# Vector-engine schedule of the second FFN slot: where the routing weights are normalised relative to the activation products and low parts

A Trainium2 kernel in raw Bass, reviewed for correctness before it was run.

## The reference

~~~python
import numpy as np
import jax
import jax.numpy as jnp
def _softmax(x, axis=-1):
    return jax.nn.softmax(x, axis=axis)
def _gelu(x):
    return jax.nn.gelu(x, approximate=True)
def _silu(x):
    return jax.nn.silu(x)
def _sigmoid(x):
    return jax.nn.sigmoid(x)
def _layernorm(x, axis=-1, eps=1e-05):
    m = jnp.mean(x, axis=axis, keepdims=True)
    v = jnp.var(x, axis=axis, keepdims=True)
    return (x - m) / jnp.sqrt(v + eps)
def _scatter_add(tgt, idx, src, axis=0):
    return tgt.at[idx].add(src)
def _segment_sum(src, seg, n):
    return jax.ops.segment_sum(src, seg, n)
kernel_name = 'mk_macaron_d1_jaxref_r8_9a9d88'
def setup_inputs(seed: int=0):
    np.random.seed(seed)
    _w = jnp.asarray
    def _L0_attn_setup():
        import jax, jax.numpy as jnp
        import numpy as np
        B, T, C = (2, 256, 256)
        NH, NKV, HD = (16, 8, 32)
        SOFTCAP = 50.0
        ROPE_BASE = 10000.0
        def _rotate_half(x):
            x1, x2 = (x[..., :x.shape[-1] // 2], x[..., x.shape[-1] // 2:])
            return jnp.concatenate((-x2, x1), axis=-1)
        def _rope_cos_sin(t, head_dim, dtype):
            inv_freq = 1.0 / ROPE_BASE ** (jnp.arange(0, head_dim, 2, dtype=jnp.int32).astype(jnp.float32) / head_dim)
            pos = jnp.arange(t, dtype=jnp.float32)
            freqs = pos[:, None] * inv_freq[None, :]
            emb = jnp.concatenate((freqs, freqs), axis=-1)
            return (jnp.cos(emb).astype(dtype)[None, None], jnp.sin(emb).astype(dtype)[None, None])
        key = jax.random.key(seed)
        ks = jax.random.split(key, 5)
        s = 0.02
        return {'X': jax.random.normal(ks[0], (B, T, C), dtype=jnp.float32), 'Wq': jax.random.normal(ks[1], (C, NH * HD), dtype=jnp.float32) * s, 'Wk': jax.random.normal(ks[2], (C, NKV * HD), dtype=jnp.float32) * s, 'Wv': jax.random.normal(ks[3], (C, NKV * HD), dtype=jnp.float32) * s, 'Wo': jax.random.normal(ks[4], (NH * HD, C), dtype=jnp.float32) * s}
    _L0_attn_in = _L0_attn_setup()
    def _L0_ffn_setup():
        import jax, jax.numpy as jnp
        import numpy as np
        B, S, H = (2, 256, 256)
        E, K, F = (32, 4, 176)
        FS = 704
        EPS = 1e-06
        CAP = 128
        key = jax.random.key(seed)
        ks = jax.random.split(key, 10)
        s = 0.02
        return {'hidden_states': jax.random.normal(ks[0], (B, S, H), jnp.float32), 'w_norm': 1.0 + 0.02 * jax.random.normal(ks[1], (H,), jnp.float32), 'w_router': s * jax.random.normal(ks[2], (H, E), jnp.float32), 'w_gate': s * jax.random.normal(ks[3], (E, H, F), jnp.float32), 'w_up': s * jax.random.normal(ks[4], (E, H, F), jnp.float32), 'w_down': s * jax.random.normal(ks[5], (E, F, H), jnp.float32), 'sw_gate': s * jax.random.normal(ks[6], (H, FS), jnp.float32), 'sw_up': s * jax.random.normal(ks[7], (H, FS), jnp.float32), 'sw_down': s * jax.random.normal(ks[8], (FS, H), jnp.float32), 'w_shared_gate': s * jax.random.normal(ks[9], (H, 1), jnp.float32)}
    _L0_ffn_in = _L0_ffn_setup()
    _d = {'L0_attn_X': _L0_attn_in['X'], 'L0_attn_Wq': _L0_attn_in['Wq'], 'L0_attn_Wk': _L0_attn_in['Wk'], 'L0_attn_Wv': _L0_attn_in['Wv'], 'L0_attn_Wo': _L0_attn_in['Wo'], 'L0_ffn_w_norm': _L0_ffn_in['w_norm'], 'L0_ffn_w_router': _L0_ffn_in['w_router'], 'L0_ffn_w_gate': _L0_ffn_in['w_gate'], 'L0_ffn_w_up': _L0_ffn_in['w_up'], 'L0_ffn_w_down': _L0_ffn_in['w_down'], 'L0_ffn_sw_gate': _L0_ffn_in['sw_gate'], 'L0_ffn_sw_up': _L0_ffn_in['sw_up'], 'L0_ffn_sw_down': _L0_ffn_in['sw_down'], 'L0_ffn_w_shared_gate': _L0_ffn_in['w_shared_gate']}
    _x0 = _d['L0_attn_X']
    _d['L0_attn_X'] = jax.random.normal(jax.random.fold_in(jax.random.key(seed), 1), (16, 256, 256), dtype=_x0.dtype)
    del _x0
    return _d
def reference(L0_attn_X, L0_attn_Wq, L0_attn_Wk, L0_attn_Wv, L0_attn_Wo, L0_ffn_w_norm, L0_ffn_w_router, L0_ffn_w_gate, L0_ffn_w_up, L0_ffn_w_down, L0_ffn_sw_gate, L0_ffn_sw_up, L0_ffn_sw_down, L0_ffn_w_shared_gate):
    def _L0_attn_ref(X, Wq, Wk, Wv, Wo):
        import jax, jax.numpy as jnp
        import numpy as np
        B, T, C = (2, 256, 256)
        NH, NKV, HD = (16, 8, 32)
        SOFTCAP = 50.0
        ROPE_BASE = 10000.0
        def _rotate_half(x):
            x1, x2 = (x[..., :x.shape[-1] // 2], x[..., x.shape[-1] // 2:])
            return jnp.concatenate((-x2, x1), axis=-1)
        def _rope_cos_sin(t, head_dim, dtype):
            inv_freq = 1.0 / ROPE_BASE ** (jnp.arange(0, head_dim, 2, dtype=jnp.int32).astype(jnp.float32) / head_dim)
            pos = jnp.arange(t, dtype=jnp.float32)
            freqs = pos[:, None] * inv_freq[None, :]
            emb = jnp.concatenate((freqs, freqs), axis=-1)
            return (jnp.cos(emb).astype(dtype)[None, None], jnp.sin(emb).astype(dtype)[None, None])
        b, t, c = X.shape
        n_rep = NH // NKV
        q = (X @ Wq).reshape(b, t, NH, HD).transpose(0, 2, 1, 3)
        k = (X @ Wk).reshape(b, t, NKV, HD).transpose(0, 2, 1, 3)
        v = (X @ Wv).reshape(b, t, NKV, HD).transpose(0, 2, 1, 3)
        cos, sin = _rope_cos_sin(t, HD, X.dtype)
        q = q * cos + _rotate_half(q) * sin
        k = k * cos + _rotate_half(k) * sin
        k = jnp.repeat(k, n_rep, axis=1)
        v = jnp.repeat(v, n_rep, axis=1)
        scale = 256.0 ** (-0.5)
        att = jnp.einsum('bhqd,bhkd->bhqk', q, k) * scale
        att = SOFTCAP * jnp.tanh(att / SOFTCAP)
        causal = jnp.tril(jnp.ones((t, t), dtype=bool))
        att = jnp.where(causal[None, None], att, -jnp.inf)
        att = jax.nn.softmax(att, axis=-1)
        y = jnp.einsum('bhqk,bhkd->bhqd', att, v)
        y = y.transpose(0, 2, 1, 3).reshape(b, t, NH * HD)
        return y @ Wo
    def _L0_ffn_ref(hidden_states, w_norm, w_router, w_gate, w_up, w_down, sw_gate, sw_up, sw_down, w_shared_gate):
        import jax, jax.numpy as jnp
        import numpy as np
        B, S, H = (2, 256, 256)
        E, K, F = (32, 4, 176)
        FS = 704
        EPS = 1e-06
        CAP = 128
        inp = hidden_states
        xf = inp.astype(jnp.float32)
        var = jnp.mean(xf * xf, axis=-1, keepdims=True)
        x = (w_norm * (xf * jax.lax.rsqrt(var + EPS))).astype(inp.dtype)
        Bq, Sq, Hq = x.shape
        x = x.reshape(-1, Hq)
        T = Bq * Sq
        logits = x @ w_router
        probs = jax.nn.softmax(logits.astype(jnp.float32), axis=-1)
        w_topk, sel = jax.lax.top_k(probs, K)
        w_topk = w_topk.astype(x.dtype)
        flat_e = sel.reshape(-1)
        order = jnp.argsort(flat_e)
        sorted_e = flat_e[order]
        counts = jnp.zeros((E,), jnp.int32).at[flat_e].add(1)
        starts = jnp.cumsum(counts) - counts
        pos = jnp.arange(T * K) - starts[sorted_e]
        tok = order // K
        valid = pos < CAP
        dest = jnp.where(valid, pos, CAP)
        buf = jnp.zeros((E, CAP + 1, Hq), x.dtype).at[sorted_e, dest].set(x[tok])
        buf = buf[:, :CAP]
        g = jnp.einsum('ech,ehf->ecf', buf, w_gate)
        u = jnp.einsum('ech,ehf->ecf', buf, w_up)
        y = jnp.einsum('ecf,efh->ech', jax.nn.silu(g) * u, w_down)
        wv = w_topk.reshape(-1)[order] * valid.astype(x.dtype)
        gath = y[sorted_e, jnp.minimum(pos, CAP - 1)]
        out = jnp.zeros((T, Hq), x.dtype).at[tok].add(gath * wv[:, None])
        sh = jax.nn.silu(x @ sw_gate) * (x @ sw_up) @ sw_down
        sh = jax.nn.sigmoid(x @ w_shared_gate) * sh
        out = out + sh
        return inp + out.reshape(Bq, Sq, Hq)
    x = L0_attn_X
    x = x + 0.5 * _L0_ffn_ref(_layernorm(x, axis=-1), L0_ffn_w_norm, L0_ffn_w_router, L0_ffn_w_gate, L0_ffn_w_up, L0_ffn_w_down, L0_ffn_sw_gate, L0_ffn_sw_up, L0_ffn_sw_down, L0_ffn_w_shared_gate)
    x = x + _L0_attn_ref(_layernorm(x, axis=-1), L0_attn_Wq, L0_attn_Wk, L0_attn_Wv, L0_attn_Wo)
    x = x + 0.5 * _L0_ffn_ref(_layernorm(x, axis=-1), L0_ffn_w_norm, L0_ffn_w_router, L0_ffn_w_gate, L0_ffn_w_up, L0_ffn_w_down, L0_ffn_sw_gate, L0_ffn_sw_up, L0_ffn_sw_down, L0_ffn_w_shared_gate)
    return x
_drawn_inputs = setup_inputs
def setup_inputs(seed=0):
    import zlib
    import numpy as np
    out = dict(_drawn_inputs(seed))
    spreads = {}
    factors = {'L0_attn_Wq': 8.0,
     'L0_attn_Wk': 8.0,
     'L0_attn_Wv': 3.769,
     'L0_attn_Wo': 3.772,
     'L0_ffn_w_norm': 8.0,
     'L0_ffn_w_router': 8.0,
     'L0_ffn_w_gate': 8.0,
     'L0_ffn_w_up': 8.0,
     'L0_ffn_w_down': 8.0,
     'L0_ffn_sw_gate': 6.956,
     'L0_ffn_sw_up': 6.87,
     'L0_ffn_sw_down': 6.856,
     'L0_ffn_w_shared_gate': 8.0}
    for name, (base, spread) in spreads.items():
        noise = np.random.default_rng([zlib.crc32(name.encode()), seed]).standard_normal(out[name].shape)
        drawn = base * np.exp(spread * noise) if base else spread * noise
        out[name] = jnp.asarray(drawn.astype(out[name].dtype))
    for name, factor in factors.items():
        out[name] = (out[name] * factor).astype(out[name].dtype)
    return out
~~~

## The kernel before

This version passed the check below.

Parts that the change does not touch are left out, as marked.

~~~python
from contextlib import ExitStack
import numpy as np
import concourse.bass as bass
from concourse import mybir
P = 128
F32 = mybir.dt.float32
F32R = mybir.dt.float32r
BF16 = mybir.dt.bfloat16
I32 = mybir.dt.int32
U32 = mybir.dt.uint32
ALU = mybir.AluOpType
ACT = mybir.ActivationFunctionType
AX = mybir.AxisListType
SEQS, SEQ, C = 16, 256, 256
T = SEQS * SEQ
KC = C // P
HEADS, KV_HEADS, HD = 16, 8, 32
REP = HEADS // KV_HEADS
E, TOPK, FE = 32, 4, 176
FS = 704
CAP = 128
LN_EPS, RMS_EPS = 1e-5, 1e-6
BLK = 512
NB = T // BLK
TJ = BLK // P
MT = 6
LAST = FS - 5 * P
GU = 2 * MT - 1
RW = E + 2
PAD = P
UNDERFLOW = -104.0
SOFTCAP = 50.0
QK_SCALE = 256.0 ** -0.5
FD = FE // 2
HELD_W = 4
HELD_ROWS = 6
HELD_Y = 4
HELD_X = 4
ZW = C + E
HELD_F = 3
STORES = (2,) * (HELD_X - 1) + (TJ, 1)
LAST_ORDER = (2, 3, 0, 1)
TILES = T // P
WARM = 36
# ... lines 45 to 318 left out
def ffn(nc, m, tag, acc, front, ins, attention_next=False):
    ctx = ExitStack()
    with ctx:
        def sb(name, shape, dt, scope=ctx):
            return scope.enter_context(nc.sbuf_tensor(f"{name}_{tag}", shape, dt))
        def psum(name, shape):
            return ctx.enter_context(nc.psum_tensor(f"{name}_{tag}", shape, F32))
        signals = []
        begun = {}
        def sem(name, total=0):
            if name not in m.shared:
                m.shared[name] = (nc.alloc_semaphore(name=name), total)
# ... lines 331 to 340 left out
        ROUTES = ((0, 1, 2), (2, 3, 4), (4, 5, 6), (6, 7, None))
        MERGED = 4
        LEAD = 18
        HALVES, THIRDS = 2, 3
        PIECES = GU * HALVES + TJ * THIRDS
        LAST_PIECE = (NB - MERGED) * PIECES
        COMBINED = NB - 1
        SPLITS_FROM = LEAD + 5 * E // 2
        COMBINE_AT = [LAST_PIECE - 12, LAST_PIECE - 9, LAST_PIECE - 7]
# ... lines 350 to 548 left out
        def on_sync(sp, before, following):
# ... lines 550 to 592 left out
            def slot(b, f, r, s):
                if s is not None:
                    load_x(s + 1)
                store_counts(f)
                store_probs(f)
                if b > 0:
                    store_base(b + 3)
                if s is not None:
                    if s + 2 < NB:
                        load_x(s + 2)
                    store_z(s)
                store_counts(r)
                if r == NB - 1:
                    load_ranks()
                if s is not None and s + 1 < NB:
                    store_z(s + 1)
                store_probs(r)
# ... lines 610 to 716 left out
        def on_tensor(pe, before, following):
# ... lines 718 to 790 left out
            def slot(b, f, r, s):
# ... lines 792 to 802 left out
                for c in range(6, GU):
                    chunk(b, c)
                    if c == (GU - 3 if s is None else GU - 1) and b > 0:
                        count(r)
                if s is not None:
                    turn(s)
                down_block(b)
                if b == 0:
                    count(r)
                if s is not None:
                    router(s)
            def slot_behind(f, r, s):
# ... lines 815 to 923 left out
        def on_scalar(act, before, following):
# ... lines 925 to 971 left out
            def slot(b, f, r, s):
# ... lines 973 to 981 left out
                a_hi_part(b, 2)
                if s is not None:
                    make_z(s)
                silu_of(b, 4)
# ... lines 986 to 988 left out
                a_hi_part(b, 5)
                if s is not None:
                    x_hi_parts(s)
                exponentials(r)
                if s is not None:
                    if s + 1 < NB:
                        make_z(s + 1)
# ... lines 996 to 1024 left out
            def followup(p):
# ... lines 1026 to 1029 left out
                if 1 <= p <= LAST_PIECE:
                    b, i = piece_of(p - 1)
                    mt = product_at(i)
                    if mt is not None:
                        a_hi_part(b, mt)
            def silu_expert(e):
                reached(act, gu_done, e + 1)
                at_least(act, prod_done, e - 1)
                nc.scalar.activation(silu_e[:, e % 2, :], gu_ps[:, 0, :], ACT.Silu).then_inc(silu_done, 1)
            def scale(e):
                reached(act, y_ready, e + 1)
                at_least(act, added, 16 * (e - HELD_Y + 1))
                nc.scalar.activation(y[:, e % HELD_Y, :], y_ps, ACT.Copy,
                                     scale=gathered_rows[:, e % HELD_ROWS, C + e:C + e + 1]).then_inc(y_scaled, 1)
            if before:
                slot_behind(*ROUTES[0])
            else:
                begin.on_scalar(act)
                make_z(0)
                weights.high_gate_up(act, 0, 1)
                x_hi_parts(0)
                weights.high_gate_up(act, 1, 4)
                take_logits(0)
                make_z(1)
                weights.high_gate_up(act, 4, 6)
                first_slot(*ROUTES[0])
            for b in range(1, MERGED):
                slot(b, *ROUTES[b])
            for p in range(0, LEAD):
                followup(p)
            for e in range(E):
                silu_expert(e)
                for p in pieces_beside(e):
                    followup(p)
                scale(e)
            for p in range(behind_experts, LAST_PIECE + 1):
                followup(p)
                n = p - SPLITS_FROM
                if attention_weights and 0 <= n < len(attention_weights.splits):
                    attention_weights.high_part(act, n)
                if following:
                    following.scalar_beside(act, LAST_PIECE - p)
        def on_vector(dve, before, following):
            def step(ins_, apart=False):
                front.step(dve, ins_, apart)
            def statistics(r):
                if r < NB:
                    front.statistics(dve, r)
            def top_experts(r):
                reached(dve, logits_ready, r + 1)
                at_least(dve, exps_ready, 2 * r)
                dve.tensor_scalar(gate_in[:], logits[:, :, E], -88.0, None, ALU.max)
                step(dve.reduce_max(row_max[:], logits[:, :, 0:E], AX.X))
                step(dve.tensor_tensor(d[:], logits[:, :, 0:E], row_max[:].unsqueeze(2).to_broadcast([P, TJ, E]),
                                       ALU.subtract))
                dve.tensor_scalar(d[:], d[:], UNDERFLOW, None, ALU.max).then_inc(top_ready, 1)
                reached(dve, top_ready, r + 1)
                for j in range(TJ):
                    ins_ = dve.max(top[:, j, :], d[:, j, :])
                step(ins_, apart=True)
                for j in range(TJ):
                    ins_ = dve.max_index(top_at[:, j, :], top[:, j, :], d[:, j, :])
                step(ins_)
                at_least(dve, pos_ready, r)
                step(dve.tensor_copy(top_f[:].rearrange("p k j -> p j k"), top_at[:, :, 0:TOPK]))
                dve.tensor_tensor(
                    chosen[:], m.iota_e[:].unsqueeze(1).to_broadcast([P, TJ * TOPK, E]),
                    top_f[:].rearrange("p k j -> p (k j)").unsqueeze(2).to_broadcast([P, TJ * TOPK, E]),
                    ALU.is_equal).then_inc(chosen_ready, 1)
            def weigh(r):
                reached(dve, exps_ready, 2 * (r + 1))
                at_least(dve, probs_stored[r % 2], 16 * (r // 2))
                step(dve.reduce_sum(total[:], exps[:], AX.X))
                step(dve.reciprocal(inv_total[:], total[:]))
                dve.scalar_tensor_tensor(out=probs[:, r % 2], in0=exps[:], scalar=0.5,
                                         in1=inv_total[:].unsqueeze(2).to_broadcast([P, TJ, E]), op0=ALU.mult,
                                         op1=ALU.mult).then_inc(probs_ready, 1)
                step(dve.tensor_scalar(gate_den[:], exp_gate[:], 2.0, 2.0, ALU.mult, ALU.add))
                step(dve.reciprocal(half_gate[:, r, :], gate_den[:]))
            def take_counts(r):
                reached(dve, pos_ready, r + 1)
                at_least(dve, counts_stored[r % 2], 16 * (r // 2))
                dve.tensor_copy(counts[:, r % 2, :], upto).then_inc(counted, 1)
            def list_stepped(ins_, n):
                ins_.then_inc(list_step, 1)
                reached(dve, list_step, n)
            def list_bounds():
                slots_ = m.slot_f[:].unsqueeze(1).to_broadcast([P, E8, P])
                reached(dve, starts_ready, 1)
                dve.tensor_scalar(start[:], starts, float(P), None, ALU.min)
                list_stepped(dve.tensor_tensor(end[:], starts, rank[:, :, P - 1], ALU.add), 1)
                dve.tensor_tensor(in_tile[:], slots_, start[:].unsqueeze(2).to_broadcast([P, E8, P]), ALU.is_ge)
                dve.tensor_tensor(to_end[:], slots_, end[:].unsqueeze(2).to_broadcast([P, E8, P]), ALU.is_lt
                                  ).then_inc(list_step, 1)
            def list_inside():
                reached(dve, list_step, 2)
                dve.tensor_tensor(in_tile[:], in_tile[:], to_end[:], ALU.mult)
            def list_tiles():
                list_stepped(dve.tensor_tensor(rank[:], rank[:], start[:].unsqueeze(2).to_broadcast([P, E8, P]), ALU.add), 3)
                dve.tensor_copy(rank[:, :, P - 1], m.tile_f[:].to_broadcast([P, E8])).then_inc(in_tile_ready, 1)
            def list_experts(r):
                s = r % 2
                done = 3 + 2 * r
                reached(dve, listed_ready, r + 1)
                dve.tensor_scalar(below[:, s], listed(r)[:, :, 0:P - 1], m.part_f[:, 0:1], None, ALU.is_le)
                list_stepped(dve.tensor_scalar(absent[:, s], listed(r)[:, :, P - 1], 0.0, m.pad_f[:, 0:1], ALU.is_equal,
                                               ALU.mult), done + 1)
                with nc.allow_low_precision(reason="counts up to 127"):
                    dve.tensor_reduce(local[:, s], below[:, s], AX.X, ALU.add)
                list_stepped(dve.scalar_tensor_tensor(out=token[:, s], in0=listed(r)[:, :, P - 1], scalar=float(P),
                                                      in1=absent[:, s], op0=ALU.mult, op1=ALU.add), done + 2)
                dve.scalar_tensor_tensor(out=slots[:, r * 4:(r + 1) * 4], in0=token[:, s], scalar=-float(P),
                                         in1=local[:, s], op0=ALU.add, op1=ALU.add).then_inc(lists_ready, 1)
            def product(b, mt):
                reached(dve, silu_ready, b * MT + mt + 1)
                reached(dve, gu_ready, b * GU + min(2 * mt + 2, GU))
                at_least(dve, a_hi_ready, b * MT + mt - 1)
                at_least(dve, a_lo_ready, b * MT + mt - 1)
                if mt < MT - 1:
                    dve.tensor_tensor(act_gu[:, mt % 2, :], silu[:, mt % 2, :], gu_bank(b, 2 * mt + 1)[:],
                                      ALU.mult).then_inc(prod_ready, 1)
                else:
                    dve.tensor_tensor(act_gu[0:LAST, mt % 2, :], silu[LAST:P, mt % 2, :], gu_bank(b, 2 * mt)[LAST:P, :],
                                      ALU.mult).then_inc(prod_ready, 1)
            def a_lo_part(b, mt):
                reached(dve, a_hi_ready, b * MT + mt + 1)
                if mt < MT - 1:
                    dve.tensor_tensor(a_lo[:, mt, :], act_gu[:, mt % 2, :], a_hi[:, mt, :].bitcast(F32),
                                      ALU.subtract).then_inc(a_lo_ready, 1)
                else:
                    dve.tensor_tensor(a_hi[LAST:P, mt, :], act_gu[0:LAST, mt % 2, :], a_hi[0:LAST, mt, :].bitcast(F32),
                                      ALU.subtract).then_inc(a_lo_ready, 1)
            def outputs(b, half):
                h = held(b)
                if b < NB - 1:
                    reached(dve, down_ready, 2 * b + half + 1)
                if b < MERGED:
                    reached(dve, base_ready, TJ * (b + 1))
                else:
                    reached(dve, base_stored, 16 * (NB - MERGED))
                if b == NB - 1:
                    reached(dve, reloaded[b - MERGED], 16)
                for j in (2 * half, 2 * half + 1):
                    if b == NB - 1:
                        reached(dve, down_ready, 2 * b + LAST_ORDER.index(j) + 1)
                    if b < MERGED or b == NB - 1:
                        under = base[h] if b < MERGED else back[b - MERGED]
                        dve.scalar_tensor_tensor(out=base[h][:, j, :], in0=down_bank(b, j), scalar=half_gate[:, b, j:j + 1],
                                                 in1=under[:, j, :], op0=ALU.mult, op1=ALU.add).then_inc(out_ready, 1)
                    else:
                        dve.tensor_scalar(base[h][:, j, :], down_bank(b, j), half_gate[:, b, j:j + 1], None,
                                          ALU.mult).then_inc(out_ready, 1)
            def combine(b):
                reached(dve, reloaded[b - MERGED], 16)
                dve.tensor_tensor(base[held(b)], base[held(b)], back[b - MERGED], ALU.add).then_inc(combined, 1)
            def first_slot(f, r, s):
                top_experts(f)
                x_lo_parts(r)
                product(0, 0)
                weights.low_gate_up(dve, 4, 8)
                take_counts(f)
                product(0, 1)
                statistics(s)
                a_lo_part(0, 0)
                product(0, 2)
                weights.low_gate_up(dve, 8, 2 * MT)
                a_lo_part(0, 1)
                product(0, 3)
                weights.low_down(dve)
                a_lo_part(0, 2)
                product(0, 4)
                a_lo_part(0, 3)
                a_lo_part(0, 4)
                product(0, 5)
                a_lo_part(0, 5)
                x_lo_parts(s)
                weigh(f)
                top_experts(r)
                statistics(s + 1)
                outputs(0, 0)
                take_counts(r)
                weigh(r)
                outputs(0, 1)
            def slot(b, f, r, s):
                top_experts(f)
                x_lo_parts(r)
                product(b, 0)
                take_counts(f)
                product(b, 1)
                behind_head = b == 1 and not before
                if behind_head:
                    statistics(s)
                else:
                    weigh(f)
                a_lo_part(b, 0)
                a_lo_part(b, 1)
                product(b, 2)
                if behind_head:
                    product(b, 3)
                top_experts(r)
                if behind_head:
                    weigh(f)
                else:
                    product(b, 3)
                a_lo_part(b, 2)
                if s is None:
                    take_counts(r)
                product(b, 4)
                a_lo_part(b, 3)
                a_lo_part(b, 4)
                product(b, 5)
                if s is not None:
                    take_counts(r)
                a_lo_part(b, 5)
                if s is not None:
                    statistics(s + 1)
                else:
                    list_bounds()
                    list_inside()
                outputs(b, 0)
                if s is not None:
                    x_lo_parts(s)
                weigh(r)
                if s is not None:
                    statistics(s + 2)
                outputs(b, 1)
            def slot_behind(f, r, s):
                before.vector_last_values(dve)
                before.vector_last_low_part(dve)
                product(0, 0)
                statistics(s)
                before.vector_last_residual(dve)
                top_experts(f)
                x_lo_parts(r)
                product(0, 1)
                take_counts(f)
                a_lo_part(0, 0)
                a_lo_part(0, 1)
                product(0, 2)
                before.sequences_stored(dve)
                weigh(f)
                product(0, 3)
                top_experts(r)
                a_lo_part(0, 2)
                product(0, 4)
                a_lo_part(0, 3)
                a_lo_part(0, 4)
                product(0, 5)
                take_counts(r)
                a_lo_part(0, 5)
                statistics(s + 1)
                outputs(0, 0)
                x_lo_parts(s)
                weigh(r)
                statistics(s + 2)
                outputs(0, 1)
            def lead():
                list_tiles()
                for p in range(0, 5):
                    followup(p)
                list_experts(0)
                for p in range(5, 9):
                    followup(p)
                list_experts(1)
                for p in range(9, 13):
                    followup(p)
                list_experts(2)
                for p in range(13, LEAD - 1):
                    followup(p)
                copy_rows(0)
                followup(LEAD - 1)
            def followup(p):
                if 2 <= p <= LAST_PIECE + 1:
                    b, i = piece_of(p - 2)
                    mt = product_at(i)
                    if mt is not None:
                        a_lo_part(b, mt)
                if 1 <= p <= LAST_PIECE:
                    b, i = piece_of(p - 1)
                    mt = product_at(i)
                    if mt is not None:
                        product(b, mt)
                    if b < NB - 1:
                        ends = (GU * HALVES + 2 * THIRDS - 1, PIECES - 1)
                    else:
                        ends = (PIECES - 1, PIECES - 3)
                    for half in range(2):
                        if i == ends[half]:
                            outputs(b, half)
            def copy_rows(e):
                reached(dve, xT_ready, e + 1)
                at_least(dve, gu_done, e - 1)
                for k in range(KC):
                    last = dve.tensor_scalar(xT[:, e % 2, k, :], xT_ps[:, k, :], m.w_norm_pairs[:, k:k + 1], None,
                                             ALU.mult)
                last.then_inc(xT_copied, 1)
            def product_expert(e):
                reached(dve, silu_done, e + 1)
                at_least(dve, prodT_ready, e - 1)
                dve.tensor_tensor(prod[:, e % 2, :], silu_e[:, e % 2, :], gu_ps[:, 1, :], ALU.mult).then_inc(prod_done, 1)
            def copy_products(e):
                reached(dve, prodT_ready, e + 1)
                at_least(dve, y_ready, e - 1)
                dve.tensor_copy(prodT[:, e % 2], prodT_ps).then_inc(prodT_copied, 1)
            if before:
                slot_behind(*ROUTES[0])
            else:
                begin.on_vector(dve)
                statistics(1)
                weights.low_gate_up(dve, 0, 1)
                x_lo_parts(0)
                weights.low_gate_up(dve, 1, 4)
                first_slot(*ROUTES[0])
            for b in range(1, MERGED):
                slot(b, *ROUTES[b])
            lead()
            for e in range(E):
                if e + 1 < E:
                    copy_rows(e + 1)
                first, *middle, last_piece = pieces_beside(e)
                followup(first)
                product_expert(e)
                for p in middle:
                    followup(p)
                copy_products(e)
                followup(last_piece)
                if e < 10 and e % 2 == 0:
                    list_experts(3 + e // 2)
            for p in range(behind_experts, LAST_PIECE + 2):
                followup(p)
                n = p - SPLITS_FROM
                if attention_weights and 0 <= n < len(attention_weights.splits):
                    attention_weights.low_part(dve, n)
                if following:
                    following.vector_beside(dve, LAST_PIECE - p)
                if p in COMBINE_AT:
                    combine(MERGED + COMBINE_AT.index(p))
        def two_banks_taken(pe):
            reached(pe, out_ready, TJ * (NB - 1) + TJ // 2)
        def all_banks_taken(pe):
            reached(pe, out_ready, TJ * NB)
        stage = Stage(signals)
        stage.on_sync, stage.on_gpsimd, stage.on_tensor = on_sync, on_gpsimd, on_tensor
        stage.on_scalar, stage.on_vector = on_scalar, on_vector
        stage.two_banks_taken, stage.all_banks_taken = two_banks_taken, all_banks_taken
        stage.turn, stage.make_z, stage.x_hi_parts, stage.x_lo_parts = turn, make_z, x_hi_parts, x_lo_parts
        stage.front, stage.input_split = front, input_split
        return stage
def attention(nc, m, src, dst, before):
    ctx = ExitStack()
    with ctx:
        def sb(name, shape, dt):
            return ctx.enter_context(nc.sbuf_tensor(f"{name}_at", shape, dt))
        def psum(name, shape):
            return ctx.enter_context(nc.psum_tensor(f"{name}_at", shape, F32))
        signals = []
        def sem(name):
            signals.append(nc.alloc_semaphore(name=f"{name}_at"))
            return signals[-1]
        QT = SEQ // P
        GROUPS = 2
        UNITS = GROUPS * QT
        PIECES = 3
        JH = 4
        PIECE_BANK = (1, 0, 0, 1)
        W = REP * SEQ
        HELD = 6
        turned = sb("turned", [P, PIECES, 2, SEQ], F32)
        by_cos = sb("by_cos", [P, PIECES, 2, SEQ], F32)
        by_sin = sb("by_sin", [P, PIECES, 2, SEQ], F32)
        a = sb("a", [P, QT, C], F32)
        aT_hi = sb("aT_hi", [P, KC, SEQ], F32R)
        aT_lo = sb("aT_lo", [P, KC, SEQ], F32R)
        xn = sb("xn", [P, HELD, QT, C], F32)
        roped = sb("roped", [P, 2, 6, SEQ], F32)
        v = sb("v", [P, 2, QT, C], F32)
        warm = sb("warm", [P, 1], F32)
        stats = sb("stats", [P, QT, 6], F32)
        moments = sb("moments", [P, QT, 2], F32)
        var_in = sb("var_in", [P, QT], F32)
        rstd = sb("rstd", [P, QT], F32)
        back = sb("back", [P, QT], F32)
        shift = sb("shift", [P, QT], F32)
        pv_sb = sb("pv_sb", [P, GROUPS, W], F32)
        BLOCKS = W // HD
        den_T = sb("den_T", [P, BLOCKS, HD], F32)
        inv_T = sb("inv_T", [P, BLOCKS], F32)
        inv_den = sb("inv_den", [P, W], F32)
        y = sb("y", [P, GROUPS, W], F32)
        y_hi = sb("y_hi", [P, GROUPS, W], F32R)
        y_lo = sb("y_lo", [P, GROUPS, W], F32R)
        o_hi = sb("o_hi", [P, 4, C], F32R)
        o_lo = sb("o_lo", [P, 4, C], F32R)
        both = sb("both", [P, GROUPS, JH, REP, P], F32)
        capped = sb("capped", [P, 2, JH, W], F32)
        probs = sb("probs", [P, UNITS, JH, W], F32)
        pj = [psum(f"pj{n}", [P, 2, SEQ]) for n in range(2)]
        scores = psum("scores", [P, JH, W])
        pv = psum("pv", [P, W])
        den = psum("den", [P, W])
        ffn_stored = sem("ffn_stored")
        all_stored = sem("all_stored")
        xn_loaded = [sem(f"xn_loaded{n}") for n in range(HELD)]
        stored = [sem(f"stored{n}") for n in range(HELD)]
        stat = sem("stat")
        marks = sem("marks")
        pool_marks = sem("pool_marks")
        var_ready = sem("var_ready")
        rstd_ready = sem("rstd_ready")
        shift_ready = sem("shift_ready")
        a_ready = sem("a_ready")
        aT_ready = sem("aT_ready")
        aT_hi_ready = sem("aT_hi_ready")
        aT_lo_ready = sem("aT_lo_ready")
        piece_ready = sem("piece_ready")
# ... lines 1445 to 1543 left out
        def output(b):
            pe.wait_ge(o_lo_ready, 1)
            pe.wait_ge(y_lo_ready, b * GROUPS + 1)
            pe.wait_ge(turned_ready, (b + 3) * PIECES if not isinstance(b, int) else min((b + 3) * PIECES, SEQS * PIECES))
            for t in range(QT):
                for g in range(GROUPS):
# ... lines 1550 to 1557 left out
        def tensor_slot(b, q, behind=True, ahead=True, further=True, following=None):
            score_unit(b, q, 0)
            if behind:
                weighted_values(b - 1, 1 - q, 3)
            if following and not ahead:
                pe.wait_ge(v_copied, SEQS)
                pe.wait_ge(turned_ready, SEQS * PIECES)
                pe.wait_ge(x2_ready, SEQS - 2)
                following.turn(0)
            if ahead:
                project(b + 1, 1 - q, 0)
                project(b + 1, 1 - q, 1)
            if behind and not following:
                denominators(b - 1, 1)
            score_unit(b, q, 1)
            if following:
                denominators(b - 1, 1)
            if ahead:
                project(b + 1, 1 - q, 3, (0,))
            if not behind:
                score_unit(b, q, 2)
                weighted_values(b, q, 0)
# ... lines 1580 to 1589 left out
            score_unit(b, q, 3)
            if following and not ahead:
                following.input_split(pe)
            if behind:
                output(b - 1)
            denominators(b, 0)
            if not behind:
                transposes(b + 2)
            weighted_values(b, q, 2)
# ... lines 1599 to 1769 left out
        def vector_slot(b, following=None):
            behind, further = b > 0, b + 2 < SEQS
            reads = following is not None and further
            if further and b != 1:
                statistics(b + 2)
            turn(b + 1, 0)
            turn(b + 1, 1)
            if behind:
                y_lo_part(b - 1, 0)
                invert(b - 1, 1)
                divide(b - 1, 1)
            if not behind:
                dve.wait_ge(o_hi_ready, 1)
                dve.tensor_tensor(o_lo[:], m.o[:], o_hi[:].bitcast(F32), ALU.subtract).then_inc(o_lo_ready, 1)
# ... lines 1784 to 1795 left out
            if reads:
                following.front.read(dve, 0, 2)
            if not behind:
                statistics(b + 3)
            if further:
# ... lines 1801 to 1955 left out
def build(nc, ins, out):
    m = Memory()
    ctx = ExitStack()
    with ctx:
        def sb(name, shape, dt):
            return ctx.enter_context(nc.sbuf_tensor(name, shape, dt))
# ... lines 1962 to 1987 left out
        m.z_rows = nc.dram_tensor("z_rows", [T + PAD, ZW], F32, kind="Internal").ap()
        m.counts = nc.dram_tensor("counts", [TILES, E, P], BF16, kind="Internal").ap()
        m.acc1 = nc.dram_tensor("acc1", [T + PAD, C], F32, kind="Internal").ap()
        m.x2 = nc.dram_tensor("x2", [T, C], F32, kind="Internal").ap()
# ... lines 1992 to 2016 left out
        def tools(stack, signals, tag):
            def sem(name):
                signals.append(nc.alloc_semaphore(name=f"{name}_{tag}"))
                return signals[-1]
            return lambda name, shape, dt: stack.enter_context(nc.sbuf_tensor(f"{name}_{tag}", shape, dt)), sem
# ... lines 2022 to 2033 left out
NAMES = {"X": "L0_attn_X", "Wq": "L0_attn_Wq", "Wk": "L0_attn_Wk", "Wv": "L0_attn_Wv", "Wo": "L0_attn_Wo",
# ... lines 2035 to 2037 left out
def rotary_tables():
    inv_freq = (np.float32(1.0) / np.float32(10000.0) ** (np.arange(0, HD, 2, dtype=np.float32) / np.float32(HD)))
    freqs = np.arange(SEQ, dtype=np.float32)[:, None] * inv_freq.astype(np.float32)[None, :]
    angle = np.tile(np.concatenate((freqs, freqs), axis=-1).T, (P // HD, 1))
    sign = np.tile(np.repeat(np.array([-1.0, 1.0], np.float32), HD // 2), P // HD)[:, None]
    return np.cos(angle).astype(np.float32), (np.sin(angle) * sign).astype(np.float32)
def kernel(**inputs):
# ... lines 2045 to 2050 left out
    ins = {name: nc.dram_tensor(f"in_{name}", a.shape, mybir.dt.from_np(a.dtype), kind="ExternalInput").ap()
           for name, a in arrays.items()}
    out = nc.dram_tensor("out", [T + PAD, C], F32, kind="ExternalOutput").ap()
# ... lines 2054 to 2057 left out
~~~

## The change

In the first FFN, which has no stage before it, slot 1 of the vector engine has a crowded middle. The change takes the softmax normalisation and shared-gate computation of the first routed block, `weigh(f)`, out of that middle and runs it after the last low part of the slot. The products and low parts that feed the tensor engine then come sooner. Other slots keep their order, and the arithmetic is unchanged.

~~~diff
--- before.py
+++ after.py
@@ -1226,11 +1226,9 @@
                 product(b, 2)
                 if behind_head:
                     product(b, 3)
                 top_experts(r)
-                if behind_head:
-                    weigh(f)
-                else:
+                if not behind_head:
                     product(b, 3)
                 a_lo_part(b, 2)
                 if s is None:
                     take_counts(r)
@@ -1240,8 +1238,10 @@
                 product(b, 5)
                 if s is not None:
                     take_counts(r)
                 a_lo_part(b, 5)
+                if behind_head:
+                    weigh(f)
                 if s is not None:
                     statistics(s + 1)
                 else:
                     list_bounds()
~~~

## The check

The check is the build for the chip, then a run in the instruction-level simulator with its race detector on. The run must end, and the outputs must be finite and agree with the reference within bounds. The ways it can end:

A. it passes
B. a data race: two accesses to the same memory (SBUF, PSUM or DRAM) that nothing orders, a PSUM bank conflict among them
C. a semaphore race: a wait that different increments can meet, or an increment or clear that is not ordered with a wait and can change what the wait sees
D. deadlock or hang: instructions wait on each other for ever, whether the build finds the cycle, the simulator stops, or the run times out
E. NaN or inf turns up in an output or on the way
F. wrong values: finite, but they differ from the reference by more than the check allows
G. a read of memory that was never written or still holds another tile's data, or an access out of bounds
H. the build refuses the kernel: no space, an operand or instruction that the hardware rules do not allow, or a check of the builder such as low-precision accumulation
I. the chip stops the program with an error

## The review, before the run

**What moves.** `behind_head` holds only for `b == 1 and not before`, so f=2, r=3, s=4. The old vector order was `top_experts(3)`, `weigh(2)`, `a_lo_part(1,2)`, `product(1,4)`, …, `a_lo_part(1,5)`. The new order puts `weigh(2)` after `a_lo_part(1,5)` and before `statistics(5)`.

**Deadlock.**
- `weigh(2)` waits for `exps_ready >= 6`. `top_experts(3)` already waits for that through `at_least(dve, exps_ready, 2 * r)`.
- It also waits for `probs_stored[0] >= 16`, which is `store_probs(0)` from slot 0.
- The work it now follows needs `silu_ready` up to 12, `gu_ready` up to 22, `a_hi_ready` up to 12, `pos_ready >= 4` and `counts_stored[1] >= 16`.
- Scalar issues `a_hi_part(b, 5)` ahead of `exponentials(r)`. The tensor engine's `count(3)` needs only `top_experts(3)`. `store_counts(1)` belongs to slot 0.
- Sync holds `load_x(6)` and `store_z(4)` behind `store_probs(2)`. Their visible consumers, such as `statistics(6)`, come after `weigh(2)` in vector order. No cycle is visible.

**Counts.** `probs_ready` still rises once per `weigh`, in order 2 then 3. `exps_ready`, `a_lo_ready`, `prod_ready` and `counted` keep their totals and order.

**Buffers found safe.**
- `probs[:, r % 2]` is guarded by `probs_stored`.
- `half_gate[:, r, :]` has a column per block, and block 2's column is read only in slot 2.
- `d` and `gate_in` are guarded by the `exps_ready` wait in `top_experts`.
- `total`, `inv_total` and `gate_den` are vector-private and stepped.

**`exps` and `exp_gate`: the least trusted place.** Neither is indexed by r in `weigh`, so block 3's values overwrite block 2's. Scalar's `exponentials(3)` must therefore come after both of these reads in `weigh(2)`:
- `probs_ready` is raised by the `scalar_tensor_tensor` that reads `exps`.
- Only after that does `step(dve.tensor_scalar(gate_den[:], exp_gate[:], 2.0, 2.0, ...))` read `exp_gate`. Neither it nor the reciprocal raises a signal meant for scalar.

In ordinary slots, and in `first_slot`, `weigh(r-1)` precedes `top_experts(r)`. The `top_ready` increment that feeds `exponentials(r)` therefore orders both reads.

In the old `behind_head` order `top_experts(3)` already ran before `weigh(2)`, so `top_ready >= 4` said nothing about `weigh(2)`. Another chain closed the gap. `weigh(2)` preceded `product(1,4)` and `product(1,5)`, which raise `prod_ready`. Scalar takes those products in `a_hi_part(b, 5)`, which stands before `exponentials(r)`.

The change cuts that chain, because both products now precede `weigh(2)`. Between `a_hi_part(1,5)` and `exponentials(3)` scalar has only `x_hi_parts(4)`. That depends on the tensor engine's `turn(4)`, which comes before `down_block(1)`. It should need nothing that vector does after `weigh(2)`.

The body of `exponentials` is not shown, so there are two cases:
- With only the `top_ready` wait, scalar may overwrite `exps` and `exp_gate` while `weigh(2)` still reads them.
- With a `probs_ready >= 3` wait as well, `exps` is safe but `exp_gate` is not. Its read is issued after that increment, and scalar's write may follow the increment at once.

Vector and scalar run independent instruction streams, so textual order across them gives nothing. Only a wait on a signal raised after the `gate_den` read would save this, and `weigh` offers scalar no dedicated one.

**Numerics, shapes, space.** No operand, dtype or allocation changes. In any interleaving that respects the buffers the values are identical. If scalar did win, block 2 would get block 3's exponentials, but the race detector should report the unordered pair first.

Chances: A 23%, B 69%, C 2%, D 3%, E 0.5%, F 1.5%, G 0.5%, H 0.3%, I 0.2%.

Forecast: B.

## The result

The version failed with a data race.

~~~text
RaceCondition: Single-core race (core 0)
WRITE(exp_gate_1) without proper synchronization with prior op READ(exp_gate_1) which is DVE instruction #192, but this WRITE is only synchronized with DVE instructions through #191.
Prior Instruction I-9224 : DVE TensorScalarPtr out=[dt.float32@gate_den_1_set:[[4, 128], [1, 4]]] in=[dt.float32@exp_gate_1_set:[[4, 128], [1, 4]], 2, 2] op0=AluOpType.mult reverse0=False op1=AluOpType.add reverse1=False apply_transpose=False is_tensor_scalar_addr=False is_scalar_tensor_tensor=False is_tensor_tensor_scan=False negate_second_output=False  update:S[stat_f1]++1
Current Instruction I-7153 : ACT Activation out=[dt.float32@exp_gate_1_set:[[4, 128], [1, 4]]] in=[dt.float32@gate_in_1_set:[[4, 128], [1, 4]], 0, -1, 0] func=ActivationFunctionType.Exp  update:S[exps_ready]++1
~~~

## The repair

A later version passed the same check. Against the failing version:

~~~diff
--- before.py
+++ after.py
@@ -1229,24 +1229,24 @@
                 top_experts(r)
                 if not behind_head:
                     product(b, 3)
                 a_lo_part(b, 2)
                 if s is None:
                     take_counts(r)
                 product(b, 4)
                 a_lo_part(b, 3)
                 a_lo_part(b, 4)
+                if behind_head:
+                    weigh(f)
                 product(b, 5)
                 if s is not None:
                     take_counts(r)
                 a_lo_part(b, 5)
-                if behind_head:
-                    weigh(f)
                 if s is not None:
                     statistics(s + 1)
                 else:
                     list_bounds()
                     list_inside()
                 outputs(b, 0)
                 if s is not None:
                     x_lo_parts(s)
                 weigh(r)
~~~

## Which parts matter

Each of these was run through the same check:

- only the part of the repair at lines 1238 to 1238 (from `product(b, 5)`) of the failing version: failed with a data race ("RaceCondition: Single-core race (core 0) / READ(exps_1) without proper synchronization with prior op WRITE(exps_1) which is Activation instruction #81, but this READ is only synchronized with Activation instructions through #78. / Prior Instruction I-7152 : ACT Activation wait:S[probs_ready]>=3 out=[dt.float32@exps_1_set:[[128, 128], [1, 128]]] in=[dt.float32@d_1_set:[[128, 128], [1, 128]], 0, 1, 0] func=ActivationFunctionType.Exp  update:S[exps_ready]++1")
- only the part of the repair at lines 1242 to 1243 (from `if behind_head:`) of the failing version: deadlocked ("DeadlockException: Deadlock detected! / simulate(): machine quiescent with 21 timeline(s) still parked — deadlock: /   core 0 I-103: parked on SemWait { wait: SyncWait { sync_type: semaphore, id: 142, ant_name: Some("probs_ready"), wait_mode: sem_ge_imm, wait_value: Some(3), wait_reg: None }, receive_overhead_ns: 0 }")

## Why

**The reader that lost its order.** `weigh(2)` reads two buffers that scalar's `exponentials` rewrites for the next block. It reads `exps` in the reduction and in the `scalar_tensor_tensor`, which ends `.then_inc(probs_ready, 1)`. After that increment it reads `exp_gate`:

`step(dve.tensor_scalar(gate_den[:], exp_gate[:], 2.0, 2.0, ALU.mult, ALU.add))`

This read raises only vector's own step semaphore, printed as `S[stat_f1]`. Neither buffer has an index by block in `weigh`.

**How the message arises.** `weigh(0)` and `weigh(1)` run in `first_slot`, so `weigh(2)` gives the third `probs_ready` increment. One of the partial runs prints I-7152, the write of `exps`, with `wait:S[probs_ready]>=3`. I-7153, the write of `exp_gate`, shows no wait of its own and inherits that one. The wait covers vector up to the `scalar_tensor_tensor`. The `exp_gate` read is the next vector instruction. That fits "only synchronized with DVE instructions through #191" against a reader at #192.

**Why it passed before.** In most slots `weigh(f)` precedes `top_experts(r)`, and `top_experts(r)` raises `top_ready` and writes the inputs of `exponentials(r)`. With `behind_head` true, `top_experts(3)` already ran ahead of `weigh(2)`, so that signal could not cover the read. The cover came from `product(1, 4)` and `product(1, 5)`, which followed `weigh(2)` and raise `prod_ready`. Scalar's slot has `a_hi_part(b, 5)` before `exponentials(r)`. The body of `a_hi_part` is left out, but it converts the product, so a wait on it is the natural reading. The change put `weigh(2)` behind both products, and only `probs_ready` remained.

**The repair.** It moves `weigh(f)` to between `a_lo_part(b, 4)` and `product(b, 5)`. The `prod_ready` increment of `product(1, 5)` then comes after the `exp_gate` read. Through `a_hi_part(1, 5)` it reaches scalar before `exponentials(3)`. This is a real ordering and a cure, though a borrowed one: `product` has nothing to do with `exp_gate`.

**The parts.** The two hunks are one move, and neither works alone.
- With only the insertion at `product(b, 5)`, `weigh(2)` runs twice. The first call brings `probs_ready` to 3 and releases the `exps` write of `exponentials(3)`. Of scalar, the second call asks only for `exps_ready >= 6`, which block 2 has already met, so its read of `exps` races that write. The run reports exactly this pair. It does not show the new place to be bad.
- With only the removal, slot 1 has no `weigh(2)`. `probs_ready` stays at 2. The next vector line that raises it is in `weigh(3)`, later in the same slot, behind `reached(dve, exps_ready, 8)`. Those counts need `exponentials(3)`, whose `exps` write waits for `probs_ready >= 3`. Each side needs the other first. The parked I-103 waits for that value. The text does not name its engine.

**Not settled.** The bodies of `exponentials` and `a_hi_part` are not printed. Issuing the `gate_den` read before the `scalar_tensor_tensor` should let `probs_ready` cover both reads in the failing version's order too. Not run.

## On a chip

Yes, in principle: the Trainium skill's architecture page says the engines run in parallel and meet only through semaphores, so scalar could put block 3's gate exponentials into `exp_gate` before vector reads block 2's, giving finite but wrong values in `half_gate[:, 2, :]`. The `exps` activation that carries the wait is numbered just ahead of the `exp_gate` write, so vector's short read would probably win most of the time. No chip run is shown.

## The review in hindsight

The forecast was right, and so was the mechanism. The deciding step was to ask what still ordered each read inside `weigh(2)` once the call had moved, instead of treating `weigh` as one unit. It saw that `probs_ready` is raised before the `exp_gate` read, found that `top_experts(3)` already ran too early to help, and named `prod_ready` through `a_hi_part(b, 5)` as the chain that the change cut.

Of its two cases, the second is what the run showed: "With a `probs_ready >= 3` wait as well, `exps` is safe but `exp_gate` is not." Choosing between them needed the body of `exponentials`, which is left out.

One phrase is a little strong: "scalar's write may follow the increment at once". The instruction released by that wait is the `exps` activation, and the `exp_gate` write comes behind it. The pair is unordered all the same.

## What to carry to other kernels

When a call is moved within one engine's stream, list every later signal of that engine which another engine waits on, and ask which of the call's reads and writes only those signals covered. A semaphore raised in the middle of a routine frees nothing that the routine reads after it. Here `probs_ready` protected `exps` but not `exp_gate`, and the missing order had come from the unrelated `prod_ready`. Test a move as a whole: half of it either repeats or drops the call with its increments, and here that gave a second race and a deadlock.
